# Adjacency counting phase: four one-hot buffers instead of two, and a new placement of the interleaved first convolution and of the per-tile finish

A Trainium2 kernel in raw Bass, reviewed for correctness before it was run.

## The reference

~~~python
import numpy as np
import jax
import jax.numpy as jnp
def _softmax(x, axis=-1):
    return jax.nn.softmax(x, axis=axis)
def _gelu(x):
    return jax.nn.gelu(x, approximate=True)
def _silu(x):
    return jax.nn.silu(x)
def _sigmoid(x):
    return jax.nn.sigmoid(x)
def _layernorm(x, axis=-1, eps=1e-05):
    m = jnp.mean(x, axis=axis, keepdims=True)
    v = jnp.var(x, axis=axis, keepdims=True)
    return (x - m) / jnp.sqrt(v + eps)
def _scatter_add(tgt, idx, src, axis=0):
    return tgt.at[idx].add(src)
def _segment_sum(src, seg, n):
    return jax.ops.segment_sum(src, seg, n)
kernel_name = 'mk_gnn_preln_d4_gnn_r8_c6f7a5'
def setup_inputs(seed: int=0):
    np.random.seed(seed)
    _w = jnp.asarray
    def _rec_inputs():
        import jax
        import jax.numpy as jnp
        _gk = jax.random.key(seed)
        x = -0.0001006 + 1 * jax.random.normal(jax.random.fold_in(_gk, 1), (6250, 96), jnp.float32)
        src = jax.random.randint(jax.random.fold_in(_gk, 2), (200000,), 0, 6250, jnp.int32)
        dst = jax.random.randint(jax.random.fold_in(_gk, 3), (200000,), 0, 6250, jnp.int32)
        _o = jnp.argsort(dst, stable=True)
        src = src[_o]
        dst = dst[_o]
        edge_attr_32 = 0.000196303 + 1.00016 * jax.random.normal(jax.random.fold_in(_gk, 12), (200000, 32), jnp.float32)
        return (x, src, dst, edge_attr_32)
    x, src, dst, edge_attr_32 = _rec_inputs()
    def _L0_gnn_setup():
        import jax, jax.numpy as jnp
        import numpy as np
        N_NODES = 6250
        N_EDGES = 100000
        D = 96
        N_LAYERS = 3
        key = jax.random.key(seed)
        ks = jax.random.split(key, 8)
        s = 1.0 / np.sqrt(D)
        x = jax.random.normal(ks[0], (N_NODES, D), dtype=jnp.float32)
        edge_index = jax.random.randint(ks[1], (2, N_EDGES), 0, N_NODES, dtype=jnp.int32)
        W_in = jax.random.normal(ks[2], (D, D), dtype=jnp.float32) * s
        b_in = jnp.zeros((D,), dtype=jnp.float32)
        gcn_W = jax.random.normal(ks[3], (N_LAYERS, D, D), dtype=jnp.float32) * s
        gcn_b = jnp.zeros((N_LAYERS, D), dtype=jnp.float32)
        W_out = jax.random.normal(ks[4], (D, D), dtype=jnp.float32) * s
        b_out = jnp.zeros((D,), dtype=jnp.float32)
        return {'x': x, 'edge_index': edge_index, 'W_in': W_in, 'b_in': b_in, 'gcn_W': gcn_W, 'gcn_b': gcn_b, 'W_out': W_out, 'b_out': b_out}
    _L0_gnn_all = _L0_gnn_setup()
    _L0_gnn_in = {k: v for k, v in _L0_gnn_all.items() if k in ('W_in', 'b_in', 'gcn_W', 'gcn_b', 'W_out', 'b_out')}
    del _L0_gnn_all
    def _L1_gnn_setup():
        import jax, jax.numpy as jnp
        import numpy as np
        N = 6250
        E = 100000
        D = 96
        def _gcn_conv(x, W, b, src, dst, norm, n):
            h = x @ W
            msg = h[src] * norm[:, None]
            out = jax.ops.segment_sum(msg, dst, num_segments=n)
            return out + b
        key = jax.random.key(seed)
        ks = jax.random.split(key, 6)
        scale = 1.0 / np.sqrt(D)
        return {'x': jax.random.normal(ks[0], (N, D), jnp.float32), 'edge_index': jax.random.randint(ks[1], (2, E), 0, N, dtype=jnp.int64), 'W1': jax.random.normal(ks[2], (D, D), jnp.float32) * scale, 'b1': jnp.zeros((D,), jnp.float32), 'a1': jnp.full((1,), 0.25, jnp.float32), 'W2': jax.random.normal(ks[3], (D, D), jnp.float32) * scale, 'b2': jnp.zeros((D,), jnp.float32)}
    _L1_gnn_all = _L1_gnn_setup()
    _L1_gnn_in = {k: v for k, v in _L1_gnn_all.items() if k in ('W1', 'b1', 'a1', 'W2', 'b2')}
    del _L1_gnn_all
    def _L2_gnn_setup():
        import jax, jax.numpy as jnp
        import numpy as np
        N, E = (6250, 100000)
        ND, ED = (96, 32)
        def _gelu(x):
            return jax.nn.gelu(x, approximate=False)
        key = jax.random.key(seed)
        ks = jax.random.split(key, 16)
        s = lambda fan_in: 1.0 / np.sqrt(fan_in)
        inp = {'x': jax.random.normal(ks[0], (N, ND), jnp.float32), 'edge_index': jax.random.randint(ks[1], (2, E), 0, N, jnp.int32), 'edge_attr': jax.random.normal(ks[2], (E, ED), jnp.float32), 'mW1': jax.random.uniform(ks[3], (ND + ED, ND), jnp.float32, -s(ND + ED), s(ND + ED)), 'mb1': jnp.zeros((ND,), jnp.float32), 'mW2': jax.random.uniform(ks[4], (ND, ND), jnp.float32, -s(ND), s(ND)), 'mb2': jnp.zeros((ND,), jnp.float32), 'gW1': jax.random.uniform(ks[5], (ND + ED, ND), jnp.float32, -s(ND + ED), s(ND + ED)), 'gb1': jnp.zeros((ND,), jnp.float32), 'gW2': jax.random.uniform(ks[6], (ND, 1), jnp.float32, -s(ND), s(ND)), 'gb2': jnp.zeros((1,), jnp.float32), 'uW1': jax.random.uniform(ks[7], (2 * ND, ND), jnp.float32, -s(2 * ND), s(2 * ND)), 'ub1': jnp.zeros((ND,), jnp.float32), 'uW2': jax.random.uniform(ks[8], (ND, ND), jnp.float32, -s(ND), s(ND)), 'ub2': jnp.zeros((ND,), jnp.float32), 'ln_g': jnp.ones((ND,), jnp.float32), 'ln_b': jnp.zeros((ND,), jnp.float32)}
        return inp
    _L2_gnn_all = _L2_gnn_setup()
    _L2_gnn_in = {k: v for k, v in _L2_gnn_all.items() if k in ('mW1', 'mb1', 'mW2', 'mb2', 'gW1', 'gb1', 'gW2', 'gb2', 'uW1', 'ub1', 'uW2', 'ub2', 'ln_g', 'ln_b')}
    del _L2_gnn_all
    def _L3_gnn_setup():
        import jax, jax.numpy as jnp
        import numpy as np
        N_NODES = 6250
        N_EDGES = 100000
        D_MODEL = 96
        HEADS = 4
        key = jax.random.key(seed)
        ks = jax.random.split(key, 6)
        scale = 1.0 / np.sqrt(D_MODEL)
        return {'embeds': jax.random.normal(ks[0], (N_NODES, D_MODEL), dtype=jnp.float32), 'qW': jax.random.normal(ks[1], (D_MODEL, D_MODEL), dtype=jnp.float32) * scale, 'kW': jax.random.normal(ks[2], (D_MODEL, D_MODEL), dtype=jnp.float32) * scale, 'vW': jax.random.normal(ks[3], (D_MODEL, D_MODEL), dtype=jnp.float32) * scale, 'rows': jax.random.randint(ks[4], (N_EDGES,), 0, N_NODES, dtype=jnp.int32), 'cols': jax.random.randint(ks[5], (N_EDGES,), 0, N_NODES, dtype=jnp.int32)}
    _L3_gnn_all = _L3_gnn_setup()
    _L3_gnn_in = {k: v for k, v in _L3_gnn_all.items() if k in ('qW', 'kW', 'vW')}
    del _L3_gnn_all
    return {'x': x, 'src': src, 'dst': dst, 'edge_attr_32': edge_attr_32, 'L0_gnn_W_in': _L0_gnn_in['W_in'], 'L0_gnn_b_in': _L0_gnn_in['b_in'], 'L0_gnn_gcn_W': _L0_gnn_in['gcn_W'], 'L0_gnn_gcn_b': _L0_gnn_in['gcn_b'], 'L0_gnn_W_out': _L0_gnn_in['W_out'], 'L0_gnn_b_out': _L0_gnn_in['b_out'], 'L1_gnn_W1': _L1_gnn_in['W1'], 'L1_gnn_b1': _L1_gnn_in['b1'], 'L1_gnn_a1': _L1_gnn_in['a1'], 'L1_gnn_W2': _L1_gnn_in['W2'], 'L1_gnn_b2': _L1_gnn_in['b2'], 'L2_gnn_mW1': _L2_gnn_in['mW1'], 'L2_gnn_mb1': _L2_gnn_in['mb1'], 'L2_gnn_mW2': _L2_gnn_in['mW2'], 'L2_gnn_mb2': _L2_gnn_in['mb2'], 'L2_gnn_gW1': _L2_gnn_in['gW1'], 'L2_gnn_gb1': _L2_gnn_in['gb1'], 'L2_gnn_gW2': _L2_gnn_in['gW2'], 'L2_gnn_gb2': _L2_gnn_in['gb2'], 'L2_gnn_uW1': _L2_gnn_in['uW1'], 'L2_gnn_ub1': _L2_gnn_in['ub1'], 'L2_gnn_uW2': _L2_gnn_in['uW2'], 'L2_gnn_ub2': _L2_gnn_in['ub2'], 'L2_gnn_ln_g': _L2_gnn_in['ln_g'], 'L2_gnn_ln_b': _L2_gnn_in['ln_b'], 'L3_gnn_qW': _L3_gnn_in['qW'], 'L3_gnn_kW': _L3_gnn_in['kW'], 'L3_gnn_vW': _L3_gnn_in['vW']}
def reference(x, src, dst, edge_attr_32, L0_gnn_W_in, L0_gnn_b_in, L0_gnn_gcn_W, L0_gnn_gcn_b, L0_gnn_W_out, L0_gnn_b_out, L1_gnn_W1, L1_gnn_b1, L1_gnn_a1, L1_gnn_W2, L1_gnn_b2, L2_gnn_mW1, L2_gnn_mb1, L2_gnn_mW2, L2_gnn_mb2, L2_gnn_gW1, L2_gnn_gb1, L2_gnn_gW2, L2_gnn_gb2, L2_gnn_uW1, L2_gnn_ub1, L2_gnn_uW2, L2_gnn_ub2, L2_gnn_ln_g, L2_gnn_ln_b, L3_gnn_qW, L3_gnn_kW, L3_gnn_vW):
    import jax
    import jax.numpy as jnp
    def _L0_gnn_ref(x, edge_index, W_in, b_in, gcn_W, gcn_b, W_out, b_out):
        import jax, jax.numpy as jnp
        import numpy as np
        N_NODES = 6250
        N_EDGES = 100000
        D = 96
        N_LAYERS = 3
        N = x.shape[0]
        loop = jnp.arange(N, dtype=edge_index.dtype)
        row = jnp.concatenate([edge_index[0], loop])
        col = jnp.concatenate([edge_index[1], loop])
        deg = jax.ops.segment_sum(jnp.ones_like(col, dtype=x.dtype), col, num_segments=N)
        dinv = jnp.where(deg > 0, jax.lax.rsqrt(deg), 0.0)
        norm = (dinv[row] * dinv[col])[:, None]
        def gcn_conv(h, W, b):
            hw = h @ W.T
            msg = norm * hw[row]
            out = jax.ops.segment_sum(msg, col, num_segments=N)
            return out + b
        h = jax.nn.relu(x @ W_in.T + b_in)
        for l in range(N_LAYERS):
            h = h + jax.nn.relu(gcn_conv(h, gcn_W[l], gcn_b[l]))
        return h @ W_out.T + b_out
    def _L1_gnn_ref(x, edge_index, W1, b1, a1, W2, b2):
        import jax, jax.numpy as jnp
        import numpy as np
        N = 6250
        E = 100000
        D = 96
        def _gcn_conv(x, W, b, src, dst, norm, n):
            h = x @ W
            msg = h[src] * norm[:, None]
            out = jax.ops.segment_sum(msg, dst, num_segments=n)
            return out + b
        n = x.shape[0]
        loop = jnp.arange(n, dtype=edge_index.dtype)
        src = jnp.concatenate([edge_index[0], loop])
        dst = jnp.concatenate([edge_index[1], loop])
        ones = jnp.ones(src.shape[0], dtype=x.dtype)
        deg = jax.ops.segment_sum(ones, dst, num_segments=n)
        dinv = jnp.where(deg > 0, jax.lax.rsqrt(deg), 0.0)
        norm = dinv[src] * dinv[dst]
        h = _gcn_conv(x, W1, b1, src, dst, norm, n)
        h = jnp.where(h > 0, h, a1 * h)
        h = _gcn_conv(h, W2, b2, src, dst, norm, n)
        return h
    def _L2_gnn_ref(x, edge_index, edge_attr, mW1, mb1, mW2, mb2, gW1, gb1, gW2, gb2, uW1, ub1, uW2, ub2, ln_g, ln_b):
        import jax, jax.numpy as jnp
        import numpy as np
        N, E = (6250, 100000)
        ND, ED = (96, 32)
        def _gelu(x):
            return jax.nn.gelu(x, approximate=False)
        src, dst = (edge_index[0], edge_index[1])
        edge_input = jnp.concatenate([x[src], edge_attr], axis=-1)
        messages = _gelu(edge_input @ mW1 + mb1) @ mW2 + mb2
        gates = jax.nn.sigmoid(_gelu(edge_input @ gW1 + gb1) @ gW2 + gb2)
        aggregated = jax.ops.segment_sum(messages * gates, dst, num_segments=x.shape[0])
        combined = jnp.concatenate([x, aggregated], axis=-1)
        update = _gelu(combined @ uW1 + ub1) @ uW2 + ub2
        h = x + update
        mu = jnp.mean(h, axis=-1, keepdims=True)
        var = jnp.mean(jnp.square(h - mu), axis=-1, keepdims=True)
        return (h - mu) * jax.lax.rsqrt(var + 1e-05) * ln_g + ln_b
    def _L3_gnn_ref(embeds, qW, kW, vW, rows, cols):
        import jax, jax.numpy as jnp
        import numpy as np
        N_NODES = 6250
        N_EDGES = 100000
        D_MODEL = 96
        HEADS = 4
        nvar, d = embeds.shape
        dh = d // HEADS
        e = rows.shape[0]
        q = (embeds[rows] @ qW).reshape(e, HEADS, dh)
        k = (embeds[cols] @ kW).reshape(e, HEADS, dh)
        v = (embeds[cols] @ vW).reshape(e, HEADS, dh)
        scores = jnp.clip(jnp.einsum('ehd,ehd->eh', q, k), -10.0, 10.0)
        exp_s = jnp.exp(scores)
        norms = jax.ops.segment_sum(exp_s, rows, num_segments=nvar)[rows]
        w = exp_s / (norms + 1e-08)
        res = jax.ops.segment_sum(w[:, :, None] * v, rows, num_segments=nvar).reshape(nvar, d)
        return embeds + res
    edge_index = jnp.stack([src, dst])
    h = jnp.maximum(_layernorm(x, axis=-1), 0.0)
    x = x + _L0_gnn_ref(h, edge_index, L0_gnn_W_in, L0_gnn_b_in, L0_gnn_gcn_W, L0_gnn_gcn_b, L0_gnn_W_out, L0_gnn_b_out)
    h = jnp.maximum(_layernorm(x, axis=-1), 0.0)
    x = x + _L1_gnn_ref(h, edge_index, L1_gnn_W1, L1_gnn_b1, L1_gnn_a1, L1_gnn_W2, L1_gnn_b2)
    h = jnp.maximum(_layernorm(x, axis=-1), 0.0)
    x = x + _L2_gnn_ref(h, edge_index, edge_attr_32, L2_gnn_mW1, L2_gnn_mb1, L2_gnn_mW2, L2_gnn_mb2, L2_gnn_gW1, L2_gnn_gb1, L2_gnn_gW2, L2_gnn_gb2, L2_gnn_uW1, L2_gnn_ub1, L2_gnn_uW2, L2_gnn_ub2, L2_gnn_ln_g, L2_gnn_ln_b)
    h = jnp.maximum(_layernorm(x, axis=-1), 0.0)
    x = x + _L3_gnn_ref(h, L3_gnn_qW, L3_gnn_kW, L3_gnn_vW, src, dst)
    return x
_drawn_inputs = setup_inputs
def setup_inputs(seed=0):
    import zlib
    import numpy as np
    out = dict(_drawn_inputs(seed))
    spreads = {'L0_gnn_b_in': (0.0, 0.1),
     'L0_gnn_gcn_b': (0.0, 0.1),
     'L0_gnn_b_out': (0.0, 0.1),
     'L1_gnn_b1': (0.0, 0.1),
     'L1_gnn_b2': (0.0, 0.1),
     'L2_gnn_mb1': (0.0, 0.1),
     'L2_gnn_mb2': (0.0, 0.1),
     'L2_gnn_gb1': (0.0, 2.0),
     'L2_gnn_ub1': (0.0, 0.429),
     'L2_gnn_ub2': (0.0, 0.1),
     'L2_gnn_ln_g': (1.0, 0.2),
     'L2_gnn_ln_b': (0.0, 0.1)}
    factors = {'L2_gnn_gW1': 8.0, 'L2_gnn_gW2': 8.0}
    for name, (base, spread) in spreads.items():
        noise = np.random.default_rng([zlib.crc32(name.encode()), seed]).standard_normal(out[name].shape)
        drawn = base * np.exp(spread * noise) if base else spread * noise
        out[name] = jnp.asarray(drawn.astype(out[name].dtype))
    for name, factor in factors.items():
        out[name] = (out[name] * factor).astype(out[name].dtype)
    return out
~~~

## The kernel before

This version passed the check below.

Parts that the change does not touch are left out, as marked.

~~~python
from contextlib import ExitStack
import numpy as np
import concourse.bass as bass
from concourse import mybir
F32 = mybir.dt.float32
BF16 = mybir.dt.bfloat16
I32 = mybir.dt.int32
ALU = mybir.AluOpType
ACT = mybir.ActivationFunctionType
AX_X = mybir.AxisListType.X
N = 6250
EDGES = 200000
D = 96
ED = 32
HEADS = 4
DH = D // HEADS
P = 128
TILES = -(-N // P)
NPAD = TILES * P
FULL = N // P
REST = N - FULL * P
GRP = 4
GROUPS = -(-TILES // GRP)
CH = P
U = 14
ITER = -(-EDGES // (CH * 2 * U))
STEPS = ITER * 2 * U
E = CH * STEPS
PADS = E - EDGES
assert PADS % (NPAD - N) == 0
EG = 4
UG = -(-U // EG)
PIECES = 4
BANKS = 7
assert U == 2 * BANKS
ROOM = 16
MW = D + 1
AW = D + HEADS
ACCS = 3
TRASH = P
AROWS = 50 * P
assert AROWS >= NPAD + TRASH
LAGS = 64
LISTS_FROM = 4
DHI = 20
GD = 8
WIN = 3 * P
SETS = 7
GRPS = TILES * P // GD
QG = GRPS // SETS
PER = P // GD
ROW = 392
KEYS = GD * TILES
SUB = 2
SUBS = GD // SUB
RUNS = PER * SUBS
KSTEP = SUB + 1
assert SUB * LAGS <= P
DEPTH = 4
assert QG * SETS == GRPS and QG <= P and E % ROW == 0
PARTS = 3
HALF = (TILES + 1) // 2
GW = 3 * D
BIASES = ["L0_gnn_b_in", "L0_gnn_b_out", "L1_gnn_b1", "L1_gnn_b2", "L2_gnn_mb1", "L2_gnn_gb1", "L2_gnn_mb2",
          "L2_gnn_ub1", "L2_gnn_ub2", "L2_gnn_ln_g", "L2_gnn_ln_b"]
WEIGHTS = ["W_in_T", "gcn_T0", "gcn_T1", "gcn_T2", "W_out_T", "L1_gnn_W1", "L1_gnn_W2", "mW1_x", "gW1_x",
           "L2_gnn_mW2", "uW1_x", "uW1_a", "L2_gnn_uW2", "L3_gnn_qW", "L3_gnn_kW", "L3_gnn_vW"]
C_ID, C_TRI, C_IOTA = 0, P, 2 * P
C_BEFORE = C_IOTA + GRP * P
C_TRASH = C_BEFORE + P
C_GRP = C_TRASH + 1
C_BOUND = C_GRP + GROUPS
C_W = C_BOUND + SETS
CONVS = 5
GATE, ATTEND = CONVS, CONVS + 1
FAST_STAGES = 11 + GROUPS
HW = 32
SB = GRP * P
LAG = 3
SLOTS = 4
MT = 7
CHUNKS = TILES // MT
RING = 3
assert CHUNKS * MT == TILES
HIGH, LOW = float(np.exp(np.float32(10.0))), float(np.exp(np.float32(-10.0)))
def shape_constants():
# ... lines 87 to 95 left out
def build(nc, x, src, dst, row_heads, src_rows, dst_rows, edge_t, consts, weights, bias, gcn_b, scalars, gate_w, mg_edge, qk_w, out):
    def dram(name, shape, dt=F32):
        return nc.dram_tensor(name, shape, dt, kind="Internal").ap()
# ... lines 99 to 112 left out
    with ExitStack() as ctx:
        def sb(name, shape, dt=F32):
            return ctx.enter_context(nc.sbuf_tensor(name, shape, dt))
        def ps(name, shape, dt=F32):
            return ctx.enter_context(nc.psum_tensor(name, shape, dt))
        def sem(name):
            return ctx.enter_context(nc.semaphore(name))
        X = sb("X", [P, TILES, D])
        H = sb("H", [P, TILES, D])
        T = sb("T", [P, TILES, D])
        VA = sb("VA", [P, TILES * (D + AW)])
        V = VA[:, 0:TILES * D].rearrange("p (t f) -> p t f", t=TILES)
        AGG = VA[:, TILES * D:].rearrange("p (t f) -> p t f", t=TILES)
        KV = VA[:, 0:TILES * 2 * D].rearrange("p (t f) -> p t f", t=TILES)
        GA = sb("GA", [P, 2 * ROOM * (GW + 2 * D)])
        G = GA[:, 0:2 * U * GW].rearrange("p (h u f) -> p h u f", h=2, u=U)
        A = GA[:, 2 * U * GW:2 * U * (GW + 2 * D)].rearrange("p (h u f) -> p h u f", h=2, u=U)
        R = sb("R", [CH, 2, U, AW])
        Mr = sb("M", [CH, ROOM, AW])
        M = Mr[:, 0:U, :]
        EA = sb("EA", [P, 2, UG, CH])
# ... lines 134 to 141 left out
        C = sb("C", [P, C_W])
        W = sb("W", [D, len(WEIGHTS), D])
        B = sb("B", [P, len(BIASES) + 3, D])
        gw2 = sb("gw2", [P, D])
        sc = sb("sc", [P, 2])
        BD = sb("BD", [P, EG, 2, D])
# ... lines 148 to 160 left out
        OH = Mr[:, :, :].rearrange("p u f -> p (u f)")[:, 0:2 * GRP * P].rearrange("p (k n) -> p k n", k=2)
# ... lines 162 to 174 left out
        below_2 = a_flat[0:QG, SETS * WIN // 2:SETS * WIN * 3 // 4].bitcast(mybir.dt.float16).rearrange("p (s f) -> p s f", s=SETS)
        below_4 = a_flat[0:QG, SETS * WIN * 3 // 4:SETS * WIN * 7 // 8].bitcast(mybir.dt.float16).rearrange("p (s f) -> p s f", s=SETS)
        place_h = a_flat[0:QG, SETS * WIN + wide:SETS * WIN * 3 // 2 + wide].bitcast(mybir.dt.float16).rearrange("p (s f) -> p s f", s=SETS)
        real_d = key_d[:, LAGS:LAGS + STEPS]
        r_flat = R[:, :, :, :].rearrange("p h u f -> p (h u f)")
        va = VA[:, :]
        t_flat = T[:, :, :].rearrange("p t f -> p (t f)")
        ea_flat = EA[:, :, :, :].rearrange("p h g e -> p (h g e)")
# ... lines 183 to 187 left out
        bounds = C[0:QG, C_BOUND:C_BOUND + SETS]
        heads_i = va[0:QG, 0:E // ROW].bitcast(I32)
        found = sets(va, E // ROW, ROW).bitcast(I32)
        win_at = E // ROW + SETS * ROW
        win_d = sets(va, win_at, WIN).bitcast(I32)
        win_s = sets(va, 0, SUBS * P).bitcast(I32)
        below = sets(t_flat, 0, E // ROW)
        below_row = sets(t_flat, 0, ROW)
        place = sets(t_flat, 0, WIN)
        lo_i = va[0:QG, SETS * SUBS * P:(SETS + 1) * SUBS * P].bitcast(I32)
        runs = SUBS * P
        lists = GRPS * SUBS
        keys = sets(va, 0, runs)
        place_2 = halves(a_flat, 0, runs)
        past_2 = halves(a_flat, SETS * WIN + wide, runs)
        src_lo = sets(a_flat, SETS * runs // 2, runs)
        keys_t = r_flat[:, 0:lists // 2].bitcast(mybir.dt.float16)
        lo_t = a_flat[:, a_flat.shape[1] - lists // 2:].bitcast(mybir.dt.float16)
        iota_lo = ea_flat[:, 0:P // 2].bitcast(mybir.dt.float16)
        iota_key = ea_flat[:, P // 2:P // 2 + SUB * TILES // 2].bitcast(mybir.dt.float16)
        here_at = P // 2 + SUB * TILES // 2
        def pairs_of(at, n):
            return ea_flat[:, at:at + n].bitcast(mybir.dt.float16).rearrange("p (k o n) -> p k o n", k=n, o=1)
        here_key = [pairs_of(here_at + b * 2 * RUNS, RUNS) for b in (0, 1)]
        here_lo = [pairs_of(here_at + (2 * b + 1) * RUNS, RUNS) for b in (0, 1)]
        node_at = here_at + 4 * RUNS
        first_n, both_n = (ap[0:QG] for ap in (pairs_of(node_at + 2 * SETS * GD, SETS * SUBS),
                                               pairs_of(node_at + 2 * SETS * GD + SETS * SUBS, SETS * SUBS)))
        deg_n = ea_flat[0:QG, node_at:node_at + SETS * GD].rearrange("p (s k) -> p s k", s=SETS)
        ends_n = ea_flat[0:QG, node_at + SETS * GD:node_at + 2 * SETS * GD].bitcast(I32).rearrange(
            "p (s k) -> p s k", s=SETS)
        rank = s_flat[0:QG, 0:SETS]
        row_f = s_flat[0:QG, SETS:2 * SETS]
        base_f = s_flat[0:QG, 2 * SETS:3 * SETS]
        row_i = s_flat[0:QG, 3 * SETS:4 * SETS].bitcast(I32)
        base_i = s_flat[0:QG, 4 * SETS:5 * SETS].bitcast(I32)
        place_ends = s_flat[0:QG, 128:128 + SETS * GD].rearrange("p (s k) -> p s k", s=SETS)
        runs_at = s_flat[0:QG, 128 + SETS * GD:128 + SETS * (GD + SUBS)].bitcast(I32)
        upto = s_flat[0:QG, 64:64 + SETS * (GD + 1)].rearrange("p (k s) -> p k s", k=GD + 1)
        m_flat = Mr[:, :, :].rearrange("p u f -> p (u f)")
        n_lo, n_key = 2 * SUBS * P // 2, 2 * SUBS * SUB * TILES // 2
        homes = [m_flat, va[:, TILES * P // 2:]]
        hots_lo = [a[:, 0:n_lo].bitcast(mybir.dt.float16).rearrange("p (c m n) -> p c m n", c=2 * SUBS, n=2) for a in homes]
        hots_key = [a[:, n_lo:n_lo + n_key].bitcast(mybir.dt.float16).rearrange("p (c m n) -> p c m n", c=2 * SUBS, n=SUB)
                    for a in homes]
        lo_pairs = iota_lo.rearrange("p (o m n) -> p o m n", o=1, n=2)
        key_pairs = iota_key.rearrange("p (o m n) -> p o m n", o=1, n=SUB)
        parts = g_flat[:, 0:TILES * PARTS * D // 2].bitcast(BF16).rearrange("p (t k f) -> p t k f", t=TILES, k=PARTS)
        blk = [b[:, 0:TILES * P // 2].bitcast(BF16) for b in (a_flat, v_flat)]
        same = [a_flat[0:CH, h * U * P:h * U * P + U * CH].rearrange("p (u j) -> p u j", u=U) for h in (0, 1)]
        krow = V[:, :, :].rearrange("p t f -> p (t f)")[0:CH, 0:2 * U * CH].bitcast(I32).rearrange(
            "p (h u j) -> p h u j", h=2, u=U)
        stmp = scratch[0:CH, 0:U * CH].rearrange("p (u j) -> p u j", u=U)
        gmg = [G[0:CH, h, :, 0:2 * D] for h in (0, 1)]
        kT = GA[:, 0:NPAD]
        Vt = GA[:, NPAD:2 * NPAD].rearrange("p (t e f) -> p t e f", t=TILES, e=HEADS)
        accT = [GA[:, 2 * NPAD + k * SB:2 * NPAD + (k + 1) * SB] for k in (0, 1)]
        q_here = TILES * D // SB
        qT = [t_flat[:, b * SB:(b + 1) * SB] if b < q_here else r_flat[:, (b - q_here) * SB:(b - q_here + 1) * SB]
              for b in range(GROUPS)]
        slot = [VA[:, k * HEADS * SB:(k + 1) * HEADS * SB].rearrange("p (e s) -> p e s", e=HEADS) for k in range(SLOTS)]
        mk_at = [GA[:, 2 * NPAD + 2 * SB:], h_flat, h_flat[:, MT * SB // 2:]]
        mk = [a[:, 0:MT * SB // 2].bitcast(BF16).rearrange("p (t s) -> p t s", t=MT) for a in mk_at]
        after = SLOTS * HEADS * SB
        ident_b = VA[:, after:after + P // 2].bitcast(BF16)
        done_t = VA[:, after + P // 2:after + P // 2 + GRP * D].rearrange("p (t f) -> p t f", t=GRP)
        rec = small[:, 0, 0:GRP * HEADS].rearrange("p (t e) -> p t e", t=GRP)
        Wqk = W[:, 0:3, :].rearrange("p n f -> p (n f)")[:, 0:2 * P].rearrange("p (k f) -> p k f", k=2)
        p_tr = [ps(f"p_tr{k}", [P, 512]) for k in (0, 1)]
        p_mm = [ps(f"p_mm{k}", [P, 512]) for k in (0, 1)]
        p_c = [*p_tr, *p_mm]
        p_four = ps("p_e", [P, 4, 512])
# ... lines 260 to 362 left out
        block = ctx.enter_context(nc.Block())
        def wait(eng, s, v):
            if not isinstance(v, int) or v > 0:
                eng.wait_ge(s, v)
        def first(i):
            return isinstance(i, int) and i == 0
        def turns(eng, body):
# ... lines 370 to 415 left out
        def _(sp):
# ... lines 417 to 433 left out
            for a in range(EG):
                load(BD[a * ED:(a + 1) * ED, a, :, :], mg_edge)
            def clear_sums(first=False):
                for a in range(ACCS):
                    if first:
# ... lines 439 to 485 left out
            def store_adjacency():
                def store(d, b):
                    sp.wait_ge(counts_moved, d * PER + PER)
                    passed(sp, sp_passed)
                    sp.dma_start(adj_v[bass.ds(d, 1), :, 0:TILES * P].rearrange("o p f -> (o p) f"), blk[b]
# ... lines 491 to 506 left out
            def scatter_pass(n, stored):
                key_rows = src_rows if n == ATTEND else dst_rows
                def lists(h, i):
                    load_src(h, i, lists_landed)
                    sp.dma_start(di[h][:, :], dst_c[:, at_batch(i, h)]).then_inc(lists_landed[h], 16)
# ... lines 512 to 521 left out
                def body(i):
                    for h in (0, 1):
# ... lines 524 to 527 left out
                        for a in range(ACCS):
                            wait(sp, scattered[n][a], i * (32 * acc_steps(a)) + 16 * acc_steps(a) * h)
                            passed(sp, sp_passed)
                        lists(h, i + 1)
# ... lines 532 to 600 left out
        def _(pool):
# ... lines 602 to 615 left out
            def sum_pass():
                pool.wait_ge(sources_landed, 16)
                pool.wait_ge(table_stored, 16 * GROUPS * 2)
                for k in range(2 * ITER):
                    wait(pool, hidden_ready, BANKS * (k - 1))
                    for j in range(U):
                        gather(G[0:CH, k % 2, j, 0:2 * D], table_mg, sources[:, U * k + j:U * k + j + 1],
# ... lines 623 to 662 left out
            def attention():
# ... lines 664 to 668 left out
                for b in range(GROUPS):
                    for n in range(TILES * b, TILES * (b + 1)):
                        for pair in (0, 1):
                            e = slot[n % SLOTS][:, 2 * pair:2 * pair + 2, 0:across(b)]
                            pool.wait_ge(exps_ready, 3 * n + 2 * pair + 1)
                            pool.tensor_scalar(e, e, HIGH, LOW, ALU.min, ALU.max).then_inc(clipped, 1)
            def way(fast):
                if fast:
# ... lines 677 to 687 left out
        def _(pe):
# ... lines 689 to 692 left out
            def first_layer():
                def turn(g):
                    pe.wait_ge(nodes_ready, g + 1)
                    wait(pe, hT_ready, g - 1)
                    for t in tiles_of(g):
                        o = (t - GRP * g) * P
# ... lines 699 to 701 left out
                for g in range(GROUPS):
                    if g + 1 < GROUPS:
                        turn(g + 1)
                    wait(pe, product_used, g - 1)
                    pe.wait_ge(hT_ready, g + 1)
                    pe.matmul(p_mm[g % 2][0:D, 0:across(g)], W[:, WEIGHTS.index("W_in_T"), :], hT[:, g % 2, 0:across(g)],
                              start=True, stop=True).then_inc(product, 1)
            def second_layer(listed):
                pe.wait_ge(product_used, GROUPS)
                for g in range(GROUPS):
                    wait(pe, product_used, at["mm"] - 1)
                    for t in tiles_of(g):
                        o = t - GRP * g
# ... lines 715 to 717 left out
                    at["mm"] += 1
                    wait(pe, hT_ready, at["turn"] + g - 1)
                    for t in tiles_of(g):
                        o = t - GRP * g
                        mm = pe.transpose(p_tr[g % 2][:, o * D:(o + 1) * D], hT_all[:, t * P:(t + 1) * P], ident[0:D, 0:D])
                    mm.then_inc(turned, 1)
                    if listed and g >= GROUPS - SETS:
                        turn_lists(g - (GROUPS - SETS))
                at["turn"] += GROUPS
# ... lines 727 to 730 left out
            def degrees():
                counts = p_e[0][:, 0:TILES]
                def count(i, h, first=False, last=False):
                    pe.wait_ge(onehot_ready, i * 2 + (1 + h))
                    for j in range(U):
                        mm = pe.matmul(counts, lo_bits[h][:, j, :], hi_bits[h][:, j, 0:TILES],
                                       start=first and j == 0, stop=last and j == U - 1)
                    mm.then_inc(onehot_used, 1)
                count(0, 0, first=True)
                count(0, 1)
                with pe.Fori(1, ITER - 1) as i:
                    count(i, 0)
                    count(i, 1)
                count(ITER - 1, 0)
                count(ITER - 1, 1, last=True)
                pe.wait_ge(deg_ready, 1)
                pe.matmul(p_e[1][:, 0:TILES], C[:, C_TRI:C_TRI + P], deg[:, :], start=True, stop=True)
                pe.matmul(p_e[2][:, 0:TILES], C[:, C_TRI + P - 1:C_TRI + P].to_broadcast((P, P)), deg[:, :],
                          start=True, stop=True).then_inc(cum_ready, 1)
            def turn_lists(s):
                pe.wait_ge(lists_ready, s + 1)
                for k in (2 * s, 2 * s + 1):
                    wait(pe, lists_kept, k - 3)
                    of = (src_lo, keys)[k % 2][:, s, :]
                    for c in range(SUBS):
                        mm = pe.transpose(p_e[k % 4][:, c * QG:(c + 1) * QG], of[:, c * P:(c + 1) * P], ident[0:QG, 0:QG])
                    mm.then_inc(lists_turned, 1)
            def count_pairs():
                pe.wait_ge(parts_ready, 1)
                pe.wait_ge(lists_kept, 2 * SETS)
                def conv(d, b, tiles_in):
                    for s in tiles_in:
                        mm = pe.matmul(p_tr[b][:, 0:PARTS * D], blk[b][:, s * P:(s + 1) * P],
                                       parts[:, s, :, :].rearrange("p k f -> p (k f)"), start=s == 0, stop=s == TILES - 1)
                        if s == TILES - 1:
                            mm.then_inc(conv_ready, 1)
                def count(d, b):
                    for g in range(PER):
                        if g == 0 and not first(d):
                            pe.wait_ge(counts_moved, d * PER)
                            pe.wait_ge(conv_used, d + (-1))
                        if g % 2 == 0:
                            pe.wait_ge(hots_ready, d * (PER // 2) + (g // 2 + 1))
                        wait(pe, counts_moved, d * PER + (g + 1 - DEPTH))
                        to = p_e[g % DEPTH][:, 0:KEYS].rearrange("p (s n) -> p s n", n=GD)
                        done = range(3 * g, 3 * g + 3 if g < PER - 1 else TILES)
                        for c in range(SUBS):
                            if not first(d):
                                conv(d + (-1), 1 - b, done[c:c + 1])
                            r = g % 2 * SUBS + c
                            mm = pe.matmul(to[:, :, c * SUB:(c + 1) * SUB],
                                           hots_lo[g // 2 % 2][:, r, :, :].rearrange("p m n -> p (m n)"),
                                           hots_key[g // 2 % 2][:, r, :, :], start=True, stop=True)
                        mm.then_inc(counts_ready, 1)
                tiles(pe, count, 0)
                pe.wait_ge(counts_moved, TILES * PER)
                conv(TILES - 1, (TILES - 1) % 2, range(TILES))
            def dense(h_in, ws):
                w_0, cols = WEIGHTS.index(ws[0]), len(ws) * D
                w_all = W[:, w_0:w_0 + len(ws), :].rearrange("p n f -> p (n f)")
                at["stage"] += 1
                pe.wait_ge(nodes_ready, at["stage"])
                def turn(g):
                    k = at["turn"] + g
                    wait(pe, hT_ready, k - 1)
                    for t in range(GRP * g, min(GRP * g + GRP, TILES)):
                        o = (t - GRP * g) * P
                        mm = pe.transpose(p_tr[k % 2][0:D, o:o + P], h_in[:, t, 0:D], ident)
                    mm.then_inc(turned, 1)
                turn(0)
                for g in range(GROUPS):
                    if g + 1 < GROUPS:
                        turn(g + 1)
                    k = at["turn"] + g
                    pe.wait_ge(hT_ready, k + 1)
                    for tiles_in in bank_tiles(g, len(ws)):
                        wait(pe, product_used, at["mm"] - 1)
                        for j, t in enumerate(tiles_in):
                            o = t - GRP * g
                            mm = pe.matmul(p_mm[at["mm"] % 2][:, j * cols:(j + 1) * cols],
                                           hT[:, k % 2, o * P:(o + 1) * P], w_all, start=True, stop=True)
                        mm.then_inc(product, 1)
                        at["mm"] += 1
                at["turn"] += GROUPS
            def close():
                for g in range(GROUPS):
                    pe.wait_ge(open_ready, g + 1)
                    wait(pe, product_used, at["mm"] - 1)
                    for t in range(GRP * g, min(GRP * g + GRP, TILES)):
                        o = t - GRP * g
# ... lines 821 to 824 left out
            def adjacency(n):
                pe.wait_ge(parts_ready, n + 1)
                m = n - 1
                def tile(d, b):
                    if not isinstance(d, int) or m or d > 1:
                        pe.wait_ge(adj_used, d + (m * TILES - 1))
                    before = (m * TILES + 1 - b) // 2
                    start = (b - m * TILES) % 2
                    landed = ((before + (d - start) // 2 + 1) * 16 if isinstance(d, int) else
                              (d - start) * 8 + (before + 1) * 16)
                    for c, (lo, hi) in enumerate(((0, HALF), (HALF, TILES))):
# ... lines 836 to 842 left out
            def edge_products(i, h):
                pe.wait_ge(edge_landed[h], i * 16 + 16)
                for g in range(UG):
                    wait(pe, edge_added, i * (2 * UG) + (h * UG + g - 1))
                    for c in (0, 1):
                        if (g, c) not in pairs:
# ... lines 849 to 853 left out
            def sum_pass():
                pe.wait_ge(hT_ready, at["turn"])
                pe.wait_ge(product_used, at["mm"])
                def body(i):
                    for h in (0, 1):
                        pe.wait_ge(edge_landed[h], i * 16 + 16)
                        for k in range(BANKS):
                            wait(pe, gelu_done, i * (2 * BANKS) + (BANKS * (h - 1) + k + 1))
                            mm = pe.matmul(p_h[k][0:CH, 0:4 * D], EA[:, h, k // 2, :],
                                           BD[:, 2 * (k % 2):2 * (k % 2) + 2, :, :].rearrange("p a b f -> p (a b f)"),
# ... lines 864 to 873 left out
            def scatter_pass(n):
                base = n * 2 * ITER
                def body(i):
                    for h in (0, 1):
                        if n == GATE:
                            edge_products(i, h)
                        pe.wait_ge(msg_ready, i * 2 + (1 + h + base))
                        wait(pe, comb_ready, i * 2 + (h + base))
                        for j in range(U):
                            mm = pe.matmul(p_c[j // 4][0:CH, (j % 4) * P:(j % 4) * P + width(n)], same[h][:, j, :],
# ... lines 884 to 886 left out
            def dense_heads(h_in):
# ... lines 888 to 891 left out
                def turn(g):
                    k = at["turn"] + g
                    wait(pe, hT_ready, k - 1)
                    for t in tiles_of(g):
                        o = (t - GRP * g) * P
# ... lines 897 to 899 left out
                for g in range(GROUPS):
# ... lines 901 to 903 left out
                    pe.wait_ge(hT_ready, k + 1)
                    wait(pe, q_ready, g - 1)
                    wait(pe, k_ready, g - 1)
                    for c in (0, 1):
                        mm = pe.matmul(p_e[2 * (g % 2) + c][:, 0:across(g)], Wqk[:, c, :], hT[:, k % 2, 0:across(g)],
                                       start=True, stop=True)
                    mm.then_inc(turned_ready, 1)
                    wait(pe, product_used, at["mm"] - 1)
                    for t in tiles_of(g):
                        o = t - GRP * g
# ... lines 914 to 918 left out
            def attention():
                def mask(n):
                    b, d = n // TILES, n % TILES
                    m = n // MT
                    if n % MT == 0:
                        pe.wait_ge(mask_landed[m % RING], 16 * (m // RING + 1))
                    wait(pe, weighed, 2 * (n - 1))
                    for t in tiles_of(b):
                        o = (t - GRP * b) * P
# ... lines 928 to 930 left out
                def scores(n):
                    b, d = n // TILES, n % TILES
                    for e in (0, 1, 3, 2):
                        rows = slice(e * HW, (e + 1) * HW)
                        if e == 0:
                            wait(pe, exps_ready, 3 * (n - 1) + 1)
                        if e == 3 and b and d == LAG + 1:
                            pe.wait_ge(heads_used, b)
                        if e == 2:
                            wait(pe, exps_ready, 3 * (n - 1) + 2)
                        to = p_e[e] if e < 3 else p_last[n % 2]
                        mm = pe.matmul(to[:, 0:across(b)], kT[rows, d * P:(d + 1) * P], qT[b][rows, 0:across(b)],
# ... lines 943 to 945 left out
                def values(n):
                    b, d = n // TILES, n % TILES
                    if d == 0:
                        wait(pe, heads_ready, b)
                    for e in range(HEADS):
                        if e % 2 == 0:
# ... lines 952 to 1017 left out
        def _(act):
# ... lines 1019 to 1082 left out
            def move_counts():
                def move(d, b):
# ... lines 1085 to 1090 left out
                    for g in range(PER):
                        act.wait_ge(counts_ready, d * PER + (g + 1))
                        act.activation(to[:, :, g * GD:(g + 1) * GD],
                                       p_e[g % DEPTH][:, 0:KEYS].rearrange("p (s n) -> p s n", n=GD), ACT.Copy
# ... lines 1095 to 1114 left out
            def sum_pass():
                def body(i):
                    for h in (0, 1):
                        wait(act, sums_ready[h], i)
                        for k in range(BANKS):
                            act.wait_ge(hidden_ready, i * (2 * BANKS) + (BANKS * h + k + 1))
# ... lines 1121 to 1159 left out
            def attention():
                for b in range(GROUPS):
                    for n in range(TILES * b, TILES * (b + 1)):
                        e = slot[n % SLOTS][:, :, 0:across(b)]
                        act.wait_ge(scores_ready, 2 * n + 1)
                        wait(act, summed, n - SLOTS + 1)
                        act.activation(e[:, 0:2, :], p_pair[:, :, 0:across(b)], ACT.Exp).then_inc(exps_ready, 1)
                        act.wait_ge(scores_ready, 2 * n + 2)
# ... lines 1168 to 1220 left out
        def _(dve):
# ... lines 1222 to 1308 left out
            for n, k in enumerate((*range(0, GD + 1, SUB), *range(1, GD + 1, SUB))):
# ... lines 1310 to 1317 left out
                if n == SUBS - 1:
                    dve.tensor_tensor(runs_at.rearrange("p (s j) -> p s j", j=SUBS),
                                      upto[:, 0:GD, :].rearrange("p (j n) s -> p s j n", n=SUB)[:, :, :, 0],
                                      base_f.unsqueeze(2).to_broadcast([QG, SETS, SUBS]), ALU.add
                                      ).then_inc(finds_wanted, 1)
# ... lines 1323 to 1325 left out
            dve.drain()
            dve.tensor_scalar(ends_n, place_ends, -1.0, 0.0, ALU.add, ALU.max).then_inc(nodes_counted, 1)
            dve.tensor_reduce(flags[0:QG, 3:4], deg_n.rearrange("p s k -> p (s k)"), AX_X, ALU.add)
            dve.drain()
            dve.tensor_tensor(flags[0:QG, 2:3], flags[0:QG, 2:3], flags[0:QG, 3:4], ALU.subtract).then_inc(flags_ready, 1)
            deg_0, deg_1 = (deg_n.rearrange("p s (j n) -> p (s j) n", n=SUB)[:, :, n:n + 1].to_broadcast([QG, SETS * SUBS, 2])
                            for n in (0, 1))
            dve.tensor_copy(first_n[:, :, 0, :], deg_0)
            dve.tensor_tensor(both_n[:, :, 0, :], deg_0, deg_1, ALU.add)
            dve.drain()
            slots = lo_pairs[0:QG].to_broadcast([QG, SETS * SUBS, P // 2, 2])
            for to, ends_at in ((place_2, first_n), (past_2, both_n)):
                dve.tensor_tensor(to.rearrange("p s (j m n) -> p (s j) m n", m=P // 2, n=2), slots,
                                  ends_at.to_broadcast([QG, SETS * SUBS, P // 2, 2]), ALU.is_ge)
            dve.drain()
            dve.tensor_tensor(place_2, place_2, past_2, ALU.add)
            dve.wait_ge(flags_summed, 1)
            dve.tensor_scalar(flag[:, :], p_e[3][:, 0:1], float(E), None, ALU.add).then_inc(flag_ready, 1)
            dve.wait_ge(inputs_landed, 16 * n_inputs)
            def prepare_lists(s):
                if s == 0:
                    dve.wait_ge(sources_found, 16 * SETS * SUBS)
                dve.tensor_single_scalar(lo_i, win_s[:, s, :], P - 1, ALU.bitwise_and)
                dve.drain()
                dve.tensor_single_scalar(win_s[:, s, :], win_s[:, s, :], 7, ALU.arith_shift_right)
                dve.tensor_copy(src_lo[:, s, :], lo_i)
                dve.drain()
                dve.scalar_tensor_tensor(out=keys[:, s, :], in0=win_s[:, s, :], scalar=float(KSTEP), in1=place_2[:, s, :],
                                         op0=ALU.mult, op1=ALU.add)
                dve.drain()
                dve.sem_inc(lists_ready, 1)
            def mark_pairs(bias_name, finish):
                def finished(d, b):
                    own_part(bass.ds(d, 1), bias_name)
                    dve.wait_ge(conv_ready, d + 1)
                    finish_tile(bass.ds(d, 1), p_tr[b], conv_used, finish)
                def mark(d, b):
                    col = bass.ds(d * RUNS, RUNS)
                    for to, of in ((here_key[b], keys_t), (here_lo[b], lo_t)):
                        dve.tensor_copy(to.rearrange("p k o n -> p k (o n)"),
                                        of[:, col].unsqueeze(2).to_broadcast([P, RUNS, 2]))
                    dve.drain()
                    for g in range(0, PER, 2):
                        wait(dve, counts_ready, d * PER + (g + 2 - DEPTH))
                        these = slice(g * SUBS, (g + 2) * SUBS)
                        dve.tensor_tensor(hots_lo[g // 2 % 2], lo_pairs.to_broadcast([P, 2 * SUBS, P // 2, 2]),
                                          here_lo[b][:, these, :, :].to_broadcast([P, 2 * SUBS, P // 2, 2]), ALU.is_equal)
                        dve.tensor_tensor(hots_key[g // 2 % 2], key_pairs.to_broadcast([P, 2 * SUBS, TILES, SUB]),
                                          here_key[b][:, these, :, :].to_broadcast([P, 2 * SUBS, TILES, SUB]), ALU.is_equal
                                          ).then_inc(hots_ready, 1)
                        if g == DEPTH and (not isinstance(d, int) or d >= 2):
                            finished(d + (-2), b)
                dve.sem_inc(conv_used, 1)
                dve.sem_inc(parts_ready, 1)
                dve.wait_ge(lists_kept, 2 * SETS)
                tiles(dve, mark, 0)
                finished(TILES - 2, TILES % 2)
                finished(TILES - 1, 1 - TILES % 2)
            def invert_degrees():
                dve.tensor_copy(st[:, 0, :], deg[:, :])
                dve.tensor_scalar(has_in[:, :], deg[:, :], 0.0, None, ALU.is_gt)
                dve.drain()
                rsqrt(1.0)
                dve.tensor_copy(dinv[:, :], st[:, 2, :])
                dve.drain()
            def degrees():
                dve.wait_ge(nodes_landed, 32)
                dve.wait_ge(zeros_landed, 16 * ACCS)
                dve.wait_ge(sources_found, 16 * SETS * SUBS)
                dve.tensor_single_scalar(dst_hi.bitcast(I32), real_d, 7, ALU.arith_shift_right)
                dve.tensor_single_scalar(dst_lo.bitcast(I32), real_d, P - 1, ALU.bitwise_and)
                dve.drain()
                dve.tensor_copy(dst_hi, dst_hi.bitcast(I32))
                dve.tensor_copy(dst_lo, dst_lo.bitcast(I32))
                dve.drain()
                def onehots(i):
                    for h in (0, 1):
                        if not first(i):
                            dve.wait_ge(onehot_used, i * 2 + (h - 1))
                        dve.tensor_tensor(lo_bits[h][:, :, :],
                                          dst_lo[:, at_batch(i, h)].unsqueeze(2).to_broadcast([CH, U, P]),
# ... lines 1407 to 1426 left out
                dve.drain()
                dve.tensor_scalar(ends[:, :], st[:, 3, :], -1.0, 0.0, ALU.add, ALU.max)
                dve.drain()
            def moments(to, of, tmp, one):
# ... lines 1431 to 1444 left out
            def norm(to, of, tmp, relu=False, centred=False):
# ... lines 1446 to 1448 left out
                if relu:
                    dve.scalar_tensor_tensor(out=to[:, :, :], in0=to[:, :, :], scalar=0.0, in1=per_node(st[:, 2, :]),
                                             op0=ALU.max, op1=ALU.mult).then_inc(nodes_ready, 1)
                else:
                    dve.tensor_tensor(to[:, :, :], to[:, :, :], per_node(st[:, 2, :]), ALU.mult)
# ... lines 1454 to 1544 left out
            def sum_pass():
                dve.tensor_copy(gate_row, gw2[0:CH, :])
                dve.drain()
                def body(i):
                    for h in (0, 1):
# ... lines 1550 to 1553 left out
                        for j in range(U):
                            before = R[:, h, j - 1, 0:MW] if j else R[:, 1 - h, U - 1, 0:MW]
                            dve.drain()
                            if j == 0:
                                wait(dve, sums_stored[h], i * 16)
                            op = dve.scalar_tensor_tensor(out=R[:, h, j, 0:MW], in0=before, scalar=kp[:, h, j:j + 1],
                                                          in1=M[:, j, 0:MW], op0=ALU.mult, op1=ALU.add)
# ... lines 1561 to 1603 left out
            def attend(i, h):
# ... lines 1605 to 1610 left out
                dve.tensor_scalar(small[:, 1, :], small[:, 0, :], 10.0, -10.0, ALU.min,
                                  ALU.max).then_inc(score_ready, 1)
                dve.wait_ge(exp_ready, i * 2 + (1 + h))
                return dve.tensor_tensor(M[:, :, 0:D].rearrange("p u (e f) -> p u e f", e=HEADS),
# ... lines 1615 to 1628 left out
            def scatter_pass(n):
                dve.wait_ge(table_stored, 16 * GROUPS * (n + 1 if n < CONVS else CONVS + 2 if n == GATE else CONVS + 4))
                def body(i):
                    for h in (0, 1):
                        leaders(n, i, h)
                        dve.wait_ge(gathered[n][h], (i + 1) * (16 * U * (2 if n == ATTEND else 1)))
                        wait(dve, combined, i * 2 + (h + n * 2 * ITER))
                        if n < CONVS:
                            op = dve.tensor_copy(M[:, :, 0:D], G[0:CH, h, :, 0:D])
# ... lines 1638 to 1787 left out
def kernel(**inputs):
# ... lines 1789 to 1817 left out
    for name, v in arrays.items():
        v = np.ascontiguousarray(v)
        feed[f"in_{name}"] = v
        args.append(nc.dram_tensor(f"in_{name}", v.shape, mybir.dt.from_np(v.dtype), kind="ExternalInput").ap())
    args.append(nc.dram_tensor("out_x", (N, D), F32, kind="ExternalOutput").ap())
# ... lines 1823 to 1826 left out
~~~

## The change

The phase that builds the adjacency counts should let VectorE run further ahead of TensorE. One-hot operands now rotate through four homes, two of them in free parts of `R` and `A`, so VectorE waits only for the counts of four pairs earlier. The convolution of the previous tile starts at group `START = 2`, which leaves ScalarE time to move the last counts, and its 49 steps are spread evenly over the 14 groups left. The finish of tile d-2 moves to the end of `mark(d)`, so that VectorE does not stall on it before it has supplied the tile's one-hots.

~~~diff
--- before.py
+++ after.py
@@ -52,8 +52,10 @@
 ROW = 392
 KEYS = GD * TILES
 SUB = 2
 SUBS = GD // SUB
+HOMES = 4
+START = 2
 RUNS = PER * SUBS
 KSTEP = SUB + 1
 assert SUB * LAGS <= P
 DEPTH = 4
@@ -225,9 +227,9 @@
         runs_at = s_flat[0:QG, 128 + SETS * GD:128 + SETS * (GD + SUBS)].bitcast(I32)
         upto = s_flat[0:QG, 64:64 + SETS * (GD + 1)].rearrange("p (k s) -> p k s", k=GD + 1)
         m_flat = Mr[:, :, :].rearrange("p u f -> p (u f)")
         n_lo, n_key = 2 * SUBS * P // 2, 2 * SUBS * SUB * TILES // 2
-        homes = [m_flat, va[:, TILES * P // 2:]]
+        homes = [m_flat, va[:, TILES * P // 2:], r_flat[:, lists // 2:], a_flat[:, TILES * P // 2:]]
         hots_lo = [a[:, 0:n_lo].bitcast(mybir.dt.float16).rearrange("p (c m n) -> p c m n", c=2 * SUBS, n=2) for a in homes]
         hots_key = [a[:, n_lo:n_lo + n_key].bitcast(mybir.dt.float16).rearrange("p (c m n) -> p c m n", c=2 * SUBS, n=SUB)
                     for a in homes]
         lo_pairs = iota_lo.rearrange("p (o m n) -> p o m n", o=1, n=2)
@@ -765,23 +767,23 @@
                         if s == TILES - 1:
                             mm.then_inc(conv_ready, 1)
                 def count(d, b):
                     for g in range(PER):
-                        if g == 0 and not first(d):
+                        if g == START and not first(d):
                             pe.wait_ge(counts_moved, d * PER)
                             pe.wait_ge(conv_used, d + (-1))
                         if g % 2 == 0:
                             pe.wait_ge(hots_ready, d * (PER // 2) + (g // 2 + 1))
                         wait(pe, counts_moved, d * PER + (g + 1 - DEPTH))
                         to = p_e[g % DEPTH][:, 0:KEYS].rearrange("p (s n) -> p s n", n=GD)
-                        done = range(3 * g, 3 * g + 3 if g < PER - 1 else TILES)
+                        done = range(*(-(-TILES * max(k, 0) // (PER - START)) for k in (g - START, g - START + 1)))
                         for c in range(SUBS):
                             if not first(d):
                                 conv(d + (-1), 1 - b, done[c:c + 1])
                             r = g % 2 * SUBS + c
                             mm = pe.matmul(to[:, :, c * SUB:(c + 1) * SUB],
-                                           hots_lo[g // 2 % 2][:, r, :, :].rearrange("p m n -> p (m n)"),
-                                           hots_key[g // 2 % 2][:, r, :, :], start=True, stop=True)
+                                           hots_lo[g // 2 % HOMES][:, r, :, :].rearrange("p m n -> p (m n)"),
+                                           hots_key[g // 2 % HOMES][:, r, :, :], start=True, stop=True)
                         mm.then_inc(counts_ready, 1)
                 tiles(pe, count, 0)
                 pe.wait_ge(counts_moved, TILES * PER)
                 conv(TILES - 1, (TILES - 1) % 2, range(TILES))
@@ -1365,16 +1367,16 @@
                         dve.tensor_copy(to.rearrange("p k o n -> p k (o n)"),
                                         of[:, col].unsqueeze(2).to_broadcast([P, RUNS, 2]))
                     dve.drain()
                     for g in range(0, PER, 2):
-                        wait(dve, counts_ready, d * PER + (g + 2 - DEPTH))
+                        wait(dve, counts_ready, d * PER + (g + 2 - 2 * HOMES))
                         these = slice(g * SUBS, (g + 2) * SUBS)
-                        dve.tensor_tensor(hots_lo[g // 2 % 2], lo_pairs.to_broadcast([P, 2 * SUBS, P // 2, 2]),
+                        dve.tensor_tensor(hots_lo[g // 2 % HOMES], lo_pairs.to_broadcast([P, 2 * SUBS, P // 2, 2]),
                                           here_lo[b][:, these, :, :].to_broadcast([P, 2 * SUBS, P // 2, 2]), ALU.is_equal)
-                        dve.tensor_tensor(hots_key[g // 2 % 2], key_pairs.to_broadcast([P, 2 * SUBS, TILES, SUB]),
+                        dve.tensor_tensor(hots_key[g // 2 % HOMES], key_pairs.to_broadcast([P, 2 * SUBS, TILES, SUB]),
                                           here_key[b][:, these, :, :].to_broadcast([P, 2 * SUBS, TILES, SUB]), ALU.is_equal
                                           ).then_inc(hots_ready, 1)
-                        if g == DEPTH and (not isinstance(d, int) or d >= 2):
+                        if g == PER - 2 and (not isinstance(d, int) or d >= 2):
                             finished(d + (-2), b)
                 dve.sem_inc(conv_used, 1)
                 dve.sem_inc(parts_ready, 1)
                 dve.wait_ge(lists_kept, 2 * SETS)
~~~

## The check

The check is the build for the chip, then a run in the instruction-level simulator with its race detector on. The run must end, and the outputs must be finite and agree with the reference within bounds. The ways it can end:

A. it passes
B. a data race: two accesses to the same memory (SBUF, PSUM or DRAM) that nothing orders, a PSUM bank conflict among them
C. a semaphore race: a wait that different increments can meet, or an increment or clear that is not ordered with a wait and can change what the wait sees
D. deadlock or hang: instructions wait on each other for ever, whether the build finds the cycle, the simulator stops, or the run times out
E. NaN or inf turns up in an output or on the way
F. wrong values: finite, but they differ from the reference by more than the check allows
G. a read of memory that was never written or still holds another tile's data, or an access out of bounds
H. the build refuses the kernel: no space, an operand or instruction that the hardware rules do not allow, or a check of the builder such as low-precision accumulation
I. the chip stops the program with an error

## The review, before the run

**One-hot homes.** A home needs `n_lo + n_key` = 512 + 392 = 904 columns.
- `r_flat[:, lists // 2:]` spans 1568–2472 of 2800, behind `keys_t` (0–1568).
- `a_flat[:, TILES * P // 2:]` spans 3136–4040, behind `blk[0]` (0–3136). It overlaps `src_lo`, which is dead after `wait_ge(lists_kept, 2 * SETS)`.
- `lo_t` sits at the end of `a_flat`. It would collide only if `a_flat` were 5376 wide. The passing version would then already have `lo_t` over live `src_lo`, so the wider view (up to 7296 columns) is nearly certain.

**One-hot reuse.** Each tile has eight pairs, a multiple of `HOMES`, so the index agrees across tiles. Overwriting the pair from four earlier needs counts up to g-7, which is `counts_ready >= 16d + g - 6`. The code waits for `g + 2 - 2 * HOMES`. Safe.

**Convolution steps.** The limits are ceil(3.5k): 0, 4, 7, 11, …, 46, 49. Groups 0 and 1 are empty, and later groups hold three or four steps. `done[c:c+1]` over four `c` covers each step once, so the start and stop flags are right.

**Count PSUM and `blk`.** `p_e[g % DEPTH]` still waits for `counts_moved >= 16d + g - 3`. `conv(d-1)` reads `blk[1-b]` after `counts_moved >= 16d`. All of `conv(d-2)` precedes `count(d, 0)` on TensorE, so the moves that rewrite `blk[b]` stay behind it.

**Deadlock.** `finished(d-2)` at g = 14 needs `conv(d-2)`, which ends in `count(d-1)`; all its one-hots are already issued. `count(d)` at g = 2 needs `conv_used >= d - 1`, supplied by `finished(d-3)` in `mark(d-1)`. No cycle.

**`p_tr` inside the loop.** `conv(d-1)` overwrites the bank of `conv(d-3)`. The initial `sem_inc(conv_used, 1)` plus finishes 0..d-3 gives d-1, exactly what is waited for. Safe while `count` issues the convolution.

**`p_tr` in the tail: least trust.** After the loop TensorE runs:

`pe.wait_ge(counts_moved, TILES * PER)`
`conv(TILES - 1, (TILES - 1) % 2, range(TILES))`

This is `conv(48)` into `p_tr[0]`, whose previous contents are `conv(46)`, read by `finished(46, 0)`. A guard would need `conv_used >= 48`. The last `conv_used` wait, in `count(48)`, asks for 47, which covers only `finished(45)`. The tail has no `conv_used` wait.

Before the change the order came indirectly. `finished(46)` ran in `mark(48)` after g = 4, and VectorE issued the one-hots for g = 6 to 14 after it. TensorE could not finish `count(48)` without their `hots_ready`, so the reads preceded the tail.

Now `if g == PER - 2` puts `finished(46)` after the g = 14 one-hots, the last of the whole phase. The final `hots_ready` is therefore raised before those reads. TensorE can finish groups 14 and 15, see ScalarE's last `counts_moved`, and start `conv(48)` with `start=True` while VectorE is still reading tile 46. `counts_moved` follows count moves from `p_e`, and nothing shown ties it to the finish.

So a TensorE write and a VectorE read of one PSUM bank are unordered. The Trainium skill's "PSUM — Partial Sum Buffer" page says such an overlap is a collision the hardware does not arbitrate, and asks for a semaphore by bank. A race detector should report it even if VectorE happens to win. Lucky timing would leave the values right; bad timing would damage tile 46.

**Numerics and shapes.** The operands are the same one-hots and the summation order over `s` is unchanged. No new dtype or access shape appears.

Chances: A 0.09, B 0.82, C 0.01, D 0.02, E 0.01, F 0.03, G 0.01, H 0.01, I 0.00.

Forecast: B.

## The result

The version failed with a data race.

~~~text
PsumBankConflict: PSUM bank conflict (core 0): PE WRITE(p_tr0) and the earlier DVE READ(p_tr0) both use PSUM bank 0, partitions 0-31, and nothing orders them: the earlier instruction is DVE instruction #1261 and engine PE is only synchronized with DVE instructions through #1259. Two engines may not access one 2048-byte PSUM bank within the same 32-partition quadrant at the same time, reads included and whether or not their bytes overlap (here partitions 0-127 on DVE and 0-127 on PE): the bank is one single-ported RAM per partition and the hardware does not arbitrate. On trn2 the NEFF runs to completion and NRT reports TRAINIUM_NC_ERROR_TYPE_PSUM_COLLISION (NRT_EXEC_COMPLETED_WITH_ERR, code 1004), a colliding read can return corrupted data and a colliding Activation or DVE write is mostly dropped; measured for every pairing of a PE write, an Activation read or write and a DVE read or write in one block, clean across quadrants and across banks. Order the two with a semaphore wait, or put them on different banks. (neuron-cc's scheduler fences such pairs, in a pass concourse does not run; Tile serializes the accesses to each PSUM bank.)
Prior Instruction I-37050 : DVE TensorReduce wait:S[conv_ready]>=47 out=[dt.float32@VA_set+9304:[[9604, 128], [1, 96]]] in=[dt.float32@p_tr0_set:[[512, 128], [1, 96], [96, 3]]] op=AluOpType.add axis=AxisListType.X  update:S[conv_used]++1
Current Instruction I-14354 :  PE Matmult wait:S[counts_moved]>=784 out=[dt.float32@p_tr0_set:[[512, 128], [1, 288]]] in=[dt.bfloat16@GA_set:[[30720, 128], [1, 288]], dt.bfloat16@GA_set+16128:[[30720, 128], [1, 128]]] start_tensor_calc=True stop_tensor_calc=False tile_size=(128, 128) tile_position=(0, 0) 
~~~

## The repair

A later version passed the same check. Against the failing version:

~~~diff
--- before.py
+++ after.py
@@ -780,18 +780,19 @@
                             if not first(d):
                                 conv(d + (-1), 1 - b, done[c:c + 1])
                             r = g % 2 * SUBS + c
                             mm = pe.matmul(to[:, :, c * SUB:(c + 1) * SUB],
                                            hots_lo[g // 2 % HOMES][:, r, :, :].rearrange("p m n -> p (m n)"),
                                            hots_key[g // 2 % HOMES][:, r, :, :], start=True, stop=True)
                         mm.then_inc(counts_ready, 1)
                 tiles(pe, count, 0)
                 pe.wait_ge(counts_moved, TILES * PER)
+                pe.wait_ge(conv_used, TILES - 1)
                 conv(TILES - 1, (TILES - 1) % 2, range(TILES))
             def dense(h_in, ws):
                 w_0, cols = WEIGHTS.index(ws[0]), len(ws) * D
                 w_all = W[:, w_0:w_0 + len(ws), :].rearrange("p n f -> p (n f)")
                 at["stage"] += 1
                 pe.wait_ge(nodes_ready, at["stage"])
                 def turn(g):
                     k = at["turn"] + g
                     wait(pe, hT_ready, k - 1)
~~~

## Why

The fault lies at the end of the counting phase, between the finish of tile 46 on VectorE and the last convolution on TensorE. `TILES` is 49. After its loop TensorE runs:

`pe.wait_ge(counts_moved, TILES * PER)`
`conv(TILES - 1, (TILES - 1) % 2, range(TILES))`

The wait value is 49 * 16 = 784, and the convolution is `conv(48)` into `p_tr[0]`. The tool's current instruction matches its first step: a PE Matmult into `p_tr0` with `wait:S[counts_moved]>=784`, `start_tensor_calc=True` and `stop_tensor_calc=False`.

The prior instruction is a DVE TensorReduce that reads `p_tr0`, waits for `conv_ready` >= 47 and raises `conv_used`. In `finished(d, b)` the wait is `d + 1`, so d is 46. That finish runs in `mark(48)`, as `finished(d + (-2), b)`, with b = 0.

`conv_used` counts one initial `sem_inc` plus one per finished tile, so the read of tile 46 raises it to 1 + 47 = 48. TensorE's last wait on it before the tail is in `count(48)`: `pe.wait_ge(conv_used, d + (-1))` asks for 47, reached by `finished(45)`. That is enough for `conv(47)`, which goes to the other bank. Nothing on TensorE asked for 48 before the tail convolution.

Before the change an indirect path stood in for that wait. With `if g == DEPTH`, `finished(46)` came before the one-hots of g = 6 to 14 in VectorE's order. TensorE needed their `hots_ready` to complete `count(48)`, and so stood behind the read.

With `if g == PER - 2`, the finish follows the one-hots of g = 14, the last that raise `hots_ready`. TensorE can then complete groups 14 and 15. ScalarE moves those counts, and `counts_moved` reaches 784 without any step that depends on the finish. The tool states the gap directly: the read is DVE instruction #1261, and PE is synchronized only through #1259.

The repair adds one line before the tail convolution: `pe.wait_ge(conv_used, TILES - 1)`. The value is 48, and the increment that reaches it is carried by the TensorReduce named in the message. It is therefore a real order between the last read of the bank and its overwrite, not a silenced check. It adds no cycle in the code shown: `finished(46)` waits for `conv(46)`, which ends in `count(47)`, and the one-hots ahead of it in `mark(48)` wait for counts of `count(47)` and `count(48)`, which TensorE issues before the tail. The older wait on `counts_moved` must stay, because `conv(48)` reads counts that ScalarE moved into `blk[0]`.

The repair keeps the four homes, `START`, the new `done` ranges and the later finish, so none of these had to be undone. Moving the finish back to `g == DEPTH` should also restore the old order (not run).

The evidence does not settle whether the two instructions overlapped in simulated time, or whether tile 46 would have come out wrong. `own_part` and `finish_tile` are among the lines left out, so which instruction #1259 is cannot be read off, though the last one-hot comparison fits.

## On a chip

It can do harm on a chip: the Trainium skill's page "PSUM — Partial Sum Buffer" reports that a TensorE write meeting a VectorE read in one bank and quadrant is not arbitrated, ends with status 1004 and mostly spoils the read; the tool message agrees on the first two and says that a colliding read can return corrupted data. Here the harm depends on timing, since VectorE may finish reading before ScalarE's last moves let TensorE go on. No chip run is shown.

## The review in hindsight

The forecast was right, and so was the place: the review put the least trust in the tail use of `p_tr` and named the bank, both tiles and the missing guard value of 48.

The deciding step was to look past the loop. Inside it, the review checked the `conv_used` wait and found d-1 sufficient. It then asked what guards the one convolution issued outside, and found that "The last `conv_used` wait, in `count(48)`, asks for 47, which covers only `finished(45)`."

The second step was to ask why the earlier version had passed with the same tail. The answer was the order through `hots_ready`, which the move from `g == DEPTH` to `g == PER - 2` cut. The tool's waits of 47 and 784 confirm both tile numbers, and the repair adds exactly the wait for 48 that the review said was absent.

## What to carry to other kernels

When a consumer step moves later in an engine's program, list every semaphore increment that used to follow it: each may have ordered that step for another engine without being meant to. Check the copy of a loop's work that is peeled off after the loop separately, because guards inside the loop body may not cover it. For each PSUM bank, count the semaphore value raised by its last reader and look for a wait on that value before the next matmul into the bank.
